# A change to a kernel

A Trainium2 kernel in raw Bass. Each change is traced through the code before it is run; then its result is given, and at the end why.

## The inputs

From the reference program:

~~~python
kernel_name = 'mk_adj_seq_d4_adj_r2_c7b231'
~~~

The reference program's inputs, by name, type and shape:

~~~text
x: float32 [128, 128, 256]
adj: int32 [128, 128, 128]
L0_gnn_Wq: float32 [256, 256]
L0_gnn_bq: float32 [256]
L0_gnn_Wk: float32 [256, 256]
L0_gnn_bk: float32 [256]
L0_gnn_Wv: float32 [256, 256]
L0_gnn_bv: float32 [256]
L0_gnn_Wo: float32 [256, 256]
L0_gnn_bo: float32 [256]
L0_gnn_gamma: float32 [256]
L0_gnn_beta: float32 [256]
L1_gnn_Wq: float32 [256, 256]
L1_gnn_Wk: float32 [256, 256]
L1_gnn_Wv: float32 [256, 256]
L1_gnn_Wo: float32 [256, 256]
L1_gnn_bo: float32 [256]
L1_gnn_gamma: float32 [256]
L1_gnn_beta: float32 [256]
L2_gnn_Wq: float32 [2, 128, 256]
L2_gnn_bq: float32 [2, 128]
L2_gnn_Wk: float32 [2, 128, 256]
L2_gnn_bk: float32 [2, 128]
L2_gnn_Wc: float32 [2, 256, 256]
L2_gnn_ln_g: float32 [2, 256]
L2_gnn_ln_b: float32 [2, 256]
L3_gnn_Wq: float32 [2, 128, 256]
L3_gnn_bq: float32 [2, 128]
L3_gnn_Wk: float32 [2, 128, 256]
L3_gnn_bk: float32 [2, 128]
L3_gnn_Wc: float32 [2, 256, 256]
L3_gnn_ln_g: float32 [2, 256]
L3_gnn_ln_b: float32 [2, 256]
~~~

## The kernel

This version passes the check below.

~~~python
from contextlib import ExitStack
import concourse.bass as bass
from concourse import mybir
F32 = mybir.dt.float32
F32R = mybir.dt.float32r
BF16 = mybir.dt.bfloat16
I32 = mybir.dt.int32
ALU = mybir.AluOpType
ACT = mybir.ActivationFunctionType
GRAPHS, N, D = 128, 128, 256
P = 128
KD = D // P
G = 2
S = 4
PASSES = GRAPHS // (G * S)
HEADS = 8
HD = D // HEADS
QUAD = P // HD
QUADS = HEADS // QUAD
LAYERS = 6
EPS = 1e-5
MASKED = 2.0**100
SCALE = [-(HD**-0.5), -(D**-0.5)] + [-(P**-0.5)] * 4
LARGEST = 3.0e38
CHUNKS = [
    [("wq0", D), ("wk0", D), ("wv0", D), ("wo0", D)],
    [("wqT1", D), ("wkT1", D), ("wvT1", D), ("wo1", D)],
    [(f"{m}{layer}", width) for layer in (2, 3) for m, width in (("wqT", P), ("wkT", P), ("wcT", D))],
    [(f"{m}{layer}", width) for layer in (4, 5) for m, width in (("wqT", P), ("wkT", P), ("wcT", D))],
]
CHUNK = KD * sum(width for _, width in CHUNKS[0])
SPLIT = {}
for _name, _width in CHUNKS[0][:3] + [("scores1", D), ("values1", D)] + CHUNKS[2] + CHUNKS[3]:
    SPLIT[_name] = (sum(KD * w for _, w in SPLIT.values()), _width)
SPLIT_COLUMNS = sum(KD * width for _, width in SPLIT.values())
ROWS = ["bv0", "bo0", "bo1"] + [f"{m}{layer}" for layer in range(LAYERS) for m in ("gamma", "beta")]
COLUMN_WIDTHS = {"bq0": KD, "bk0": KD}
COLUMN_WIDTHS |= {f"{m}{layer}": 1 for layer in range(2, LAYERS) for m in ("bq", "bk")}
COLUMNS = {name: sum(list(COLUMN_WIDTHS.values())[:n]) for n, name in enumerate(COLUMN_WIDTHS)}
COLUMN_COUNT = sum(COLUMN_WIDTHS.values())
GROUPS = PASSES * S
PERIOD = LAYERS - 1
STEP = PERIOD - 1
L0_LEAD = 12
FIRST = -L0_LEAD
LAST = PERIOD * (GROUPS - 1) + STEP * (LAYERS - 2) + 3
SLOTS = range(FIRST, LAST + 1)
def item(i):
    layer = 1 if i % PERIOD == 0 else LAYERS - i % PERIOD
    group = (i - STEP * (layer - 1)) // PERIOD
    return (layer, group) if 0 <= group < GROUPS else None
def due(i, lead):
    group, rest = divmod(i + lead, PERIOD)
    return group if rest == 0 and 0 <= group < GROUPS else None
ITEMS = [i for i in SLOTS if item(i)]
NTH = {i: n for n, i in enumerate(ITEMS)}
def after(i):
    return NTH[i] + 1
NORMS = [n for i in SLOTS for n in ([("item", i - 2)] if item(i - 2) else []) +
         ([("group", due(i, 2))] if due(i, 2) is not None else [])]
NORM_AT = {n: at for at, n in enumerate(NORMS)}
def layer_and_group(norm):
    kind, which = norm
    return (0, which) if kind == "group" else item(which)
def late_values(i):
    return i % PERIOD == STEP
def source_of(i):
    layer, group = item(i)
    return ("group", group) if layer == 1 else ("item", i - STEP)
KEPT = [i for i in ITEMS if item(i)[0] > 1]
KEPT_AT = {i: at for at, i in enumerate(KEPT)}
def after_unit(group, j):
    return group * QUAD + j + 1
def gnn_stack(nc: bass.Bass, x_in, xT_in, adj_in, w_in, rows_in, cols_in, eye_in, out):
    ctx = ExitStack()
    def sb(name, shape, dtype=F32):
        return ctx.enter_context(nc.sbuf_tensor(name, [P] + shape, dtype))
    def sem(name):
        return ctx.enter_context(nc.semaphore(name))
    def bank(name):
        return ctx.enter_context(nc.psum_tensor(name, [P, 512], F32))
    with ctx:
        w_hi = sb("w_hi", [SPLIT_COLUMNS], F32R)
        w_lo = sb("w_lo", [SPLIT_COLUMNS], F32R)
        wo0 = sb("wo0", [KD, D])
        rows = sb("rows", [len(ROWS), D])
        cols = sb("cols", [COLUMN_COUNT])
        eye = sb("eye", [P])
        eye16 = sb("eye16", [P], BF16)
        late_weights = sb("late_weights", [CHUNK])
        LOADS = 2
        x0 = sb("x0", [LOADS, G, D])
        x0T = sb("x0T", [LOADS, KD, G, N])
        adj = sb("adj", [LOADS, G, N], I32)
        x0T_hi = sb("x0T_hi", [LOADS, KD, G, N], F32R)
        x0T_lo = sb("x0T_lo", [LOADS, KD, G, N], F32R)
        q0T = sb("q0T", [KD, G, N])
        k0T = sb("k0T", [KD, G, N])
        v0 = sb("v0", [LOADS, G, D])
        probs0 = sb("probs0", [QUAD, G, QUADS, N])
        probs0T = sb("probs0T", [QUAD, G, QUADS, N])
        headsT = sb("headsT", [QUADS, G, N])
        negmax0 = sb("negmax0", [QUAD, G, QUADS])
        total0 = sb("total0", [QUAD, G, QUADS])
        rtotal0 = sb("rtotal0", [QUAD, G, QUADS])
        HELD = 6
        mask = sb("mask", [HELD, G, N], BF16)
        valid = sb("valid", [HELD, G])
        rvalid = sb("rvalid", [HELD, G])
        x = sb("x", [HELD, G, D])
        RING = 2
        xT_hi = sb("xT_hi", [RING, KD, G, N], F32R)
        xT_lo = sb("xT_lo", [RING, KD, G, N], F32R)
        xT = sb("xT", [KD, G, N])
        qT = sb("qT", [KD, G, N])
        kT = sb("kT", [G, N])
        v = sb("v", [RING, G, D])
        probs = sb("probs", [RING, G, N])
        probsT = sb("probsT", [RING, G, N])
        SMALL = 4
        negmax = sb("negmax", [SMALL, G])
        total = sb("total", [SMALL, G])
        rtotal = sb("rtotal", [SMALL, G])
        YS = 4
        y = sb("y", [YS, G, D])
        bn = sb("bn", [YS, G, 6])
        mv = sb("mv", [YS, G, 2])
        var_eps = sb("var_eps", [YS, G])
        rstd = sb("rstd", [YS, G])
        minus_half = sb("minus_half", [G])
        STORES = 2
        x_out = sb("x_out", [STORES, G, D])
        score_bank = bank("score_bank")
        context_bank = bank("context_bank")
        qk_bank = bank("qk_bank")
        value_bank = bank("value_bank")
        unit_bank = [bank(f"unit_bank{j}") for j in range(QUAD)]
        v0_bank, q0_bank, k0_bank, join_bank = unit_bank
        heads_bank = v0_bank
        first_loaded = sem("first_loaded")
        rest_loaded = sem("rest_loaded")
        later_loaded = [sem(f"chunk{chunk}_loaded") for chunk in (2, 3)]
        x0T_loaded = [sem(f"x0T_loaded{ring}") for ring in range(LOADS)]
        x0_loaded = [sem(f"x0_loaded{ring}") for ring in range(LOADS)]
        adj_loaded = [sem(f"adj_loaded{ring}") for ring in range(LOADS)]
        stored = [sem(f"stored{ring}") for ring in range(STORES)]
        consts_ready = sem("consts_ready")
        w0_hi_ready = sem("w0_hi_ready")
        w0_lo_ready = sem("w0_lo_ready")
        wo0_ready = sem("wo0_ready")
        eye16_ready = sem("eye16_ready")
        fused_in_psum = sem("fused_in_psum")
        w1_hi_ready = sem("w1_hi_ready")
        w1_lo_ready = sem("w1_lo_ready")
        later_hi_ready = sem("later_hi_ready")
        later_lo_ready = sem("later_lo_ready")
        x0T_hi_ready = sem("x0T_hi_ready")
        x0T_lo_ready = sem("x0T_lo_ready")
        q0_in_psum = sem("q0_in_psum")
        q0_ready = sem("q0_ready")
        k0_in_psum = sem("k0_in_psum")
        k0_ready = sem("k0_ready")
        v0_in_psum = sem("v0_in_psum")
        v0_ready = sem("v0_ready")
        scores0_in_psum = sem("scores0_in_psum")
        negmax0_ready = sem("negmax0_ready")
        exp0_ready = sem("exp0_ready")
        rtotal0_ready = sem("rtotal0_ready")
        probs0_ready = sem("probs0_ready")
        probs0T_in_psum = sem("probs0T_in_psum")
        probs0T_ready = sem("probs0T_ready")
        headsT_in_psum = sem("headsT_in_psum")
        headsT_ready = sem("headsT_ready")
        join_in_psum = sem("join_in_psum")
        residual0_ready = sem("residual0_ready")
        mask_ready = sem("mask_ready")
        valid_ready = sem("valid_ready")
        xT_in_psum = sem("xT_in_psum")
        xT_hi_ready = sem("xT_hi_ready")
        xT_ready = sem("xT_ready")
        xT_lo_ready = sem("xT_lo_ready")
        qk_in_psum = sem("qk_in_psum")
        qk_ready = sem("qk_ready")
        v_in_psum = sem("v_in_psum")
        v_ready = sem("v_ready")
        scores_in_psum = sem("scores_in_psum")
        negmax_ready = sem("negmax_ready")
        exp_ready = sem("exp_ready")
        rtotal_ready = sem("rtotal_ready")
        kept_ready = sem("kept_ready")
        probsT_in_psum = sem("probsT_in_psum")
        probsT_ready = sem("probsT_ready")
        context_in_psum = sem("context_in_psum")
        y_ready = sem("y_ready")
        stats_ready = sem("stats_ready")
        minus_half_ready = sem("minus_half_ready")
        var_eps_ready = sem("var_eps_ready")
        rstd_ready = sem("rstd_ready")
        z_ready = sem("z_ready")
        zg_ready = sem("zg_ready")
        x_ready = sem("x_ready")
        dve_step = sem("dve_step")
        def split(which, name, kd, lo=0, hi=None):
            at, width = SPLIT[name]
            return which[:, at + kd * width + lo:at + kd * width + (width if hi is None else hi)]
        def row_of_each(name):
            return rows[:, ROWS.index(name):ROWS.index(name) + 1, :].to_broadcast([P, G, D])
        def col(name, ft=0):
            return cols[:, COLUMNS[name] + ft:COLUMNS[name] + ft + 1]
        def by_graph(psum, width):
            return psum[:, 0:G * width].rearrange("p (g n) -> p g n", g=G)
        def flat(t):
            return t.rearrange("p g n -> p (g n)")
        def flat3(t):
            return t.rearrange("p k g n -> p (k g n)")
        def flat_unit(t):
            return t.rearrange("p g q n -> p (g q n)")
        def staged(chunk):
            if chunk == 0:
                return probs0T.ap().rearrange("p j g q n -> p (j g q n)")
            if chunk == 1:
                return probs0.ap().rearrange("p j g q n -> p (j g q n)")
            if chunk == 2:
                return x[:, HELD - 4:].rearrange("p s g d -> p (s g d)")
            return late_weights[:, :]
        def raw(name, kd, lo=0, hi=None):
            for chunk, members in enumerate(CHUNKS):
                at = 0
                for member, width in members:
                    if member == name:
                        return staged(chunk)[:, at + kd * width + lo:at + kd * width + (hi or width)]
                    at += KD * width
        first_columns = KD * 3 * D
        fused_at = [SPLIT["scores1"][0], SPLIT["values1"][0]]
        fused_bank = [score_bank, context_bank]
        later_at = [SPLIT["wqT2"][0], SPLIT["wqT4"][0]]
        def ring(i):
            return NTH[i] % RING
        def small(i):
            return NTH[i] % SMALL
        def held(i):
            return item(i)[1] % HELD
        block = ctx.enter_context(nc.Block())
        @block.sync
        def _(sp):
            def load_chunk(chunk, semaphore):
                sp.dma_start(staged(chunk), w_in[:, chunk * CHUNK:(chunk + 1) * CHUNK]).then_inc(semaphore, 16)
            def load_x0T(group):
                r = group % LOADS
                sp.dma_start(x0T[:, r], xT_in[group // S][:, group % S]).then_inc(x0T_loaded[r], 16)
            def load_x0(group):
                r = group % LOADS
                sp.dma_start(x0[:, r], x_in[group // S][:, group % S]).then_inc(x0_loaded[r], 16)
            def load_adj(group):
                r = group % LOADS
                sp.dma_start(adj[:, r], adj_in[group // S][:, group % S]).then_inc(adj_loaded[r], 16)
            def store(group):
                sp.wait_ge(x_ready, NORM_AT["item", PERIOD * group + STEP * (LAYERS - 2)] + 1)
                sp.dma_start(out[group // S][:, group % S], x_out[:, group % STORES]).then_inc(stored[group % STORES], 16)
            sp.dma_start(cols[:, :], cols_in).then_inc(first_loaded, 16)
            load_chunk(0, first_loaded)
            load_x0T(0)
            load_chunk(1, rest_loaded)
            sp.dma_start(rows[:, :, :], rows_in.partition_broadcast(P)).then_inc(rest_loaded, 16)
            sp.dma_start(eye[:, :], eye_in).then_inc(rest_loaded, 16)
            load_adj(0)
            load_x0T(1)
            load_chunk(2, later_loaded[0])
            load_x0(0)
            load_chunk(3, later_loaded[1])
            load_adj(1)
            load_x0(1)
            for i in SLOTS:
                if (group := due(i, 12)) is not None and group + LOADS < GROUPS:
                    sp.wait_ge(x0T_lo_ready, group + 1)
                    load_x0T(group + LOADS)
                if (group := due(i, 8)) is not None and group + LOADS < GROUPS:
                    sp.wait_ge(mask_ready, group + 1)
                    load_adj(group + LOADS)
                if (group := due(i, 2)) is not None and group + LOADS < GROUPS:
                    sp.wait_ge(y_ready, G * (NORM_AT["group", group] + 1))
                    load_x0(group + LOADS)
                if item(i - 2) and item(i - 2)[0] == LAYERS - 1:
                    store(item(i - 2)[1])
            for ring_stored in stored:
                sp.wait_ge(ring_stored, 16 * GROUPS // STORES)
        @block.tensor
        def _(pe):
            def project(psum, hi, lo, parts):
                for n, (name, at) in enumerate(parts):
                    halves = ((w_lo, hi), (w_hi, hi), (w_hi, lo))
                    for kd in range(KD):
                        for w, xT_half in halves:
                            mm = pe.matmul(psum[:, n * G * N:(n + 1) * G * N], split(w, name, kd, at, at + P),
                                           flat(xT_half[:, kd]), start=kd == 0 and w is w_lo,
                                           stop=kd == KD - 1 and xT_half is lo)
                return mm
            def values(psum, hi, lo, name, g):
                for kd in range(KD):
                    for w, xT_half in ((w_lo, hi), (w_hi, hi), (w_hi, lo)):
                        mm = pe.matmul(psum[:, g * D:(g + 1) * D], xT_half[:, kd, g], split(w, name, kd),
                                       start=kd == 0 and w is w_lo, stop=kd == KD - 1 and xT_half is lo)
                return mm
            def project_v0(group):
                r = group % LOADS
                pe.wait_ge(x0T_lo_ready, group + 1)
                if group > 0:
                    pe.wait_ge(probs0T_ready, after_unit(group - 1, 0))
                for g in range(G):
                    mm = values(v0_bank, x0T_hi[:, r], x0T_lo[:, r], "wv0", g)
                mm.then_inc(v0_in_psum, 1)
            def project_q0(group):
                r = group % LOADS
                if group > 0:
                    pe.wait_ge(probs0T_ready, after_unit(group - 1, 1))
                project(q0_bank, x0T_hi[:, r], x0T_lo[:, r], [("wq0", 0), ("wq0", P)]).then_inc(q0_in_psum, 1)
            def project_k0(group):
                r = group % LOADS
                if group > 0:
                    pe.wait_ge(probs0T_ready, after_unit(group - 1, 2))
                project(k0_bank, x0T_hi[:, r], x0T_lo[:, r], [("wk0", 0), ("wk0", P)]).then_inc(k0_in_psum, 1)
            def score0(group):
                pe.wait_ge(v0_ready, group + 1)
                pe.wait_ge(q0_ready, group + 1)
                pe.wait_ge(k0_ready, group + 1)
                if group > 0:
                    pe.wait_ge(headsT_ready, group)
                    pe.wait_ge(y_ready, G * (NORM_AT["group", group - 1] + 1))
                pe.wait_ge(mask_ready, group + 1)
                for j in range(QUAD):
                    pe.matmul(unit_bank[j][:, :], eye16[:, :],
                              mask[:, group % HELD].unsqueeze(2).to_broadcast([P, G, QUADS, N]),
                              start=True, stop=False)
                for g in range(G):
                    for quad in range(QUADS):
                        for j in range(QUAD):
                            r = j * HD
                            mm = pe.matmul(unit_bank[j][:, (g * QUADS + quad) * N:(g * QUADS + quad + 1) * N],
                                           q0T[r:r + HD, quad, g], k0T[r:r + HD, quad, g], start=False,
                                           stop=g == G - 1 and quad == QUADS - 1,
                                           tile_position=(r, 0))
                mm.then_inc(scores0_in_psum, 1)
            def transpose_probs0(group, j):
                pe.wait_ge(probs0_ready, after_unit(group, j))
                for g in range(G):
                    for quad in range(QUADS):
                        t = pe.transpose(unit_bank[j][:, (g * QUADS + quad) * N:(g * QUADS + quad + 1) * N],
                                         probs0[:, j, g, quad], eye[:, :])
                t.then_inc(probs0T_in_psum, 1)
            def heads0(group):
                pe.wait_ge(probs0T_ready, after_unit(group, QUAD - 1))
                pe.wait_ge(v0_ready, min(group + 2, GROUPS))
                for g in range(G):
                    for quad in range(QUADS):
                        for j in range(QUAD):
                            r, head = j * HD, quad * QUAD + j
                            mm = pe.matmul(heads_bank[r:r + HD, (quad * G + g) * N:(quad * G + g + 1) * N],
                                           v0[:, group % LOADS, g, head * HD:(head + 1) * HD], probs0T[:, j, g, quad],
                                           start=True, stop=True, tile_position=(0, r))
                mm.then_inc(headsT_in_psum, 1)
            def join_heads(group):
                pe.wait_ge(headsT_ready, group + 1)
                for g in range(G):
                    for kd in range(KD):
                        mm = pe.matmul(join_bank[:, g * D:(g + 1) * D], headsT[:, kd, g], wo0[:, kd],
                                       start=kd == 0, stop=kd == KD - 1)
                mm.then_inc(join_in_psum, 1)
            def fuse_layer1():
                pe.wait_ge(rest_loaded, 48)
                for psum, left, right in zip(fused_bank, ("wqT1", "wvT1"), ("wkT1", "wo1")):
                    for ft in range(KD):
                        for kd in range(KD):
                            mm = pe.matmul(psum[:, ft * D:(ft + 1) * D], raw(left, kd, ft * P, ft * P + P),
                                           raw(right, kd), start=kd == 0, stop=kd == KD - 1)
                    mm.then_inc(fused_in_psum, 1)
            def transpose_x(i):
                layer, group = item(i)
                pe.wait_ge(x_ready, NORM_AT[source_of(i)] + 1)
                if NTH[i] > 0:
                    pe.wait_ge(qk_ready, NTH[i])
                for kd in range(KD):
                    for g in range(G):
                        t = pe.transpose(qk_bank[:, (kd * G + g) * N:(kd * G + g + 1) * N],
                                         x[:, group % HELD, g, kd * P:(kd + 1) * P], eye[:, :])
                t.then_inc(xT_in_psum, 1)
            def project_qk(i):
                layer, group = item(i)
                parts = [("scores1", 0), ("scores1", P)] if layer == 1 else [(f"wqT{layer}", 0), (f"wkT{layer}", 0)]
                pe.wait_ge(xT_lo_ready, after(i))
                project(qk_bank, xT_hi[:, ring(i)], xT_lo[:, ring(i)], parts).then_inc(qk_in_psum, 1)
            def project_v(i, g):
                layer, group = item(i)
                if g == 0 and NTH[i] > 0:
                    pe.wait_ge(v_ready, NTH[i])
                mm = values(value_bank, xT_hi[:, ring(i)], xT_lo[:, ring(i)],
                            "values1" if layer == 1 else f"wcT{layer}", g)
                if g == G - 1:
                    mm.then_inc(v_in_psum, 1)
            def score(i):
                layer, group = item(i)
                pe.wait_ge(qk_ready, after(i))
                if NTH[i] > 0:
                    pe.wait_ge(probsT_ready, NTH[i])
                pe.matmul(score_bank[:, 0:G * N], eye16[:, :], flat(mask[:, group % HELD]), start=True, stop=False)
                for g in range(G):
                    if layer == 1:
                        for kd in range(KD):
                            mm = pe.matmul(score_bank[:, g * N:(g + 1) * N], qT[:, kd, g], xT[:, kd, g],
                                           start=False, stop=g == G - 1 and kd == KD - 1)
                    else:
                        mm = pe.matmul(score_bank[:, g * N:(g + 1) * N], qT[:, 0, g], kT[:, g],
                                       start=False, stop=g == G - 1)
                mm.then_inc(scores_in_psum, 1)
            def transpose_probs(i):
                pe.wait_ge(exp_ready, after(i))
                for g in range(G):
                    t = pe.transpose(score_bank[:, g * N:(g + 1) * N], probs[:, ring(i), g], eye[:, :])
                t.then_inc(probsT_in_psum, 1)
            def context(i):
                pe.wait_ge(probsT_ready, after(i))
                pe.wait_ge(v_ready, after(i))
                if NTH[i] > 0:
                    pe.wait_ge(y_ready, G * (NORM_AT["item", ITEMS[NTH[i] - 1]] + 1))
                for g in range(G):
                    mm = pe.matmul(context_bank[:, g * D:(g + 1) * D], probsT[:, ring(i), g], v[:, ring(i), g],
                                   start=True, stop=True)
                mm.then_inc(context_in_psum, 1)
            pe.wait_ge(w0_lo_ready, 1)
            pe.wait_ge(eye16_ready, 1)
            for i in SLOTS:
                if i == 0:
                    pe.wait_ge(w1_lo_ready, 2)
                if i in (STEP, 3 * STEP):
                    pe.wait_ge(later_lo_ready, 1 if i == STEP else 2)
                if item(i - 1):
                    score(i - 1)
                if item(i - 1) and late_values(i - 1):
                    project_v(i - 1, 1)
                if (group := due(i, 6)) is not None:
                    score0(group)
                if (group := due(i, 4)) is not None:
                    transpose_probs0(group, 1)
                if (group := due(i, 8)) is not None:
                    project_q0(group)
                if (group := due(i, 7)) is not None:
                    project_k0(group)
                if item(i - 2):
                    context(i - 2)
                if item(i):
                    project_qk(i)
                if (group := due(i, 9)) is not None:
                    project_v0(group)
                if (group := due(i, 3)) is not None:
                    transpose_probs0(group, 3)
                if (group := due(i, 2)) is not None:
                    join_heads(group)
                if item(i - 1):
                    transpose_probs(i - 1)
                if item(i):
                    project_v(i, 0)
                if item(i) and not late_values(i):
                    project_v(i, 1)
                if (group := due(i, 5)) is not None:
                    transpose_probs0(group, 0)
                if (group := due(i, 4)) is not None:
                    transpose_probs0(group, 2)
                if (group := due(i, 3)) is not None:
                    heads0(group)
                if item(i + 1):
                    transpose_x(i + 1)
                if i == -7:
                    fuse_layer1()
        @block.scalar
        def _(act):
            act.preload_act_table_set("natural_log_exp_and_others")
            def split_x0T(group):
                r = group % LOADS
                act.wait_ge(x0T_loaded[r], 16 * (group // LOADS + 1))
                act.copy(flat3(x0T_hi[:, r]), flat3(x0T[:, r])).then_inc(x0T_hi_ready, 1)
            def move_q0(group):
                act.wait_ge(q0_in_psum, group + 1)
                for ft in range(KD):
                    m = act.activation(flat(q0T[:, ft]), q0_bank[:, ft * G * N:(ft + 1) * G * N], ACT.Identity,
                                       bias=col("bq0", ft), scale=SCALE[0])
                m.then_inc(q0_ready, 1)
            def move_k0(group):
                act.wait_ge(k0_in_psum, group + 1)
                for ft in range(KD):
                    m = act.activation(flat(k0T[:, ft]), k0_bank[:, ft * G * N:(ft + 1) * G * N], ACT.Identity,
                                       bias=col("bk0", ft))
                m.then_inc(k0_ready, 1)
            def exp0(group, j):
                act.wait_ge(negmax0_ready, after_unit(group, j))
                for g in range(G):
                    for quad in range(QUADS):
                        at = (g * QUADS + quad) * N
                        e = act.activation(probs0[:, j, g, quad], unit_bank[j][:, at:at + N], ACT.Exp, scale=-1.0,
                                           bias=negmax0[:, j, g, quad:quad + 1],
                                           accum_out=total0[:, j, g, quad:quad + 1])
                e.then_inc(exp0_ready, 1)
            def move_probs0T(group, j):
                act.wait_ge(probs0T_in_psum, after_unit(group, j))
                act.copy(flat_unit(probs0T[:, j]), unit_bank[j][:, :]).then_inc(probs0T_ready, 1)
            def move_headsT(group):
                act.wait_ge(headsT_in_psum, group + 1)
                act.copy(flat3(headsT[:, :]), heads_bank[:, :]).then_inc(headsT_ready, 1)
            def split_hi(i):
                layer, group = item(i)
                act.wait_ge(xT_in_psum, after(i))
                if NTH[i] >= RING:
                    act.wait_ge(v_in_psum, after(i) - RING)
                act.copy(flat3(xT_hi[:, ring(i)]), qk_bank[:, :]).then_inc(xT_hi_ready, 1)
                if layer == 1:
                    act.copy(flat3(xT[:, :]), qk_bank[:, :]).then_inc(xT_ready, 1)
            def move_qk(i):
                layer, group = item(i)
                act.wait_ge(qk_in_psum, after(i))
                if layer == 1:
                    m = act.activation(flat3(qT[:, :]), qk_bank[:, :], ACT.Copy, scale=SCALE[1])
                else:
                    act.activation(flat(qT[:, 0]), qk_bank[:, 0:G * N], ACT.Identity, bias=col(f"bq{layer}"),
                                   scale=SCALE[layer])
                    m = act.activation(flat(kT[:, :]), qk_bank[:, G * N:2 * G * N], ACT.Identity,
                                       bias=col(f"bk{layer}"))
                m.then_inc(qk_ready, 1)
            def move_v(i):
                act.wait_ge(v_in_psum, after(i))
                act.copy(flat(v[:, ring(i)]), value_bank[:, :]).then_inc(v_ready, 1)
            def softmax(i):
                act.wait_ge(negmax_ready, after(i))
                for g in range(G):
                    e = act.activation(probs[:, ring(i), g], score_bank[:, g * N:(g + 1) * N], ACT.Exp, scale=-1.0,
                                       bias=negmax[:, small(i), g:g + 1], accum_out=total[:, small(i), g:g + 1])
                e.then_inc(exp_ready, 1)
            def move_probsT(i):
                act.wait_ge(probsT_in_psum, after(i))
                act.copy(flat(probsT[:, ring(i)]), score_bank[:, 0:G * N]).then_inc(probsT_ready, 1)
            act.wait_ge(first_loaded, 32)
            act.copy(w_hi[:, 0:first_columns], staged(0)[:, 0:first_columns]).then_inc(w0_hi_ready, 1)
            for kd in range(KD):
                m = act.copy(wo0[:, kd], raw("wo0", kd))
            m.then_inc(wo0_ready, 1)
            def split_fused(n):
                act.wait_ge(fused_in_psum, n + 1)
                act.copy(w_hi[:, fused_at[n]:fused_at[n] + KD * D], fused_bank[n][:, :]).then_inc(w1_hi_ready, 1)
            def split_later(n):
                act.wait_ge(later_loaded[n], 16)
                act.copy(w_hi[:, later_at[n]:later_at[n] + CHUNK], staged(2 + n)).then_inc(later_hi_ready, 1)
            act.wait_ge(consts_ready, 1)
            for i in SLOTS:
                if item(i):
                    split_hi(i)
                if item(i - 1) and item(i - 1)[0] != 1 and not late_values(i - 1):
                    move_v(i - 1)
                if (group := due(i, 4)) is not None:
                    move_probs0T(group, 0)
                if (group := due(i, 3)) is not None:
                    move_probs0T(group, 2)
                if (group := due(i, 2)) is not None:
                    move_headsT(group)
                if (group := due(i, 12)) is not None:
                    split_x0T(group)
                if item(i - 1):
                    softmax(i - 1)
                if item(i - 1) and late_values(i - 1):
                    move_v(i - 1)
                if (group := due(i, 6)) is not None:
                    exp0(group, 0)
                if (group := due(i, 5)) is not None:
                    exp0(group, 2)
                if (group := due(i, 4)) is not None:
                    move_probs0T(group, 1)
                    exp0(group, 3)
                if (group := due(i, 8)) is not None:
                    move_q0(group)
                if (group := due(i, 7)) is not None:
                    move_k0(group)
                if item(i):
                    move_qk(i)
                if item(i - 1):
                    move_probsT(i - 1)
                if (group := due(i, 6)) is not None:
                    exp0(group, 1)
                if (group := due(i, 3)) is not None:
                    move_probs0T(group, 3)
                if i == -7:
                    split_fused(0)
                    split_fused(1)
                if i in (-5, -4):
                    split_later(i + 5)
        @block.vector
        def _(dve):
            steps = [0]
            def note(instruction):
                steps[0] += 1
                instruction.then_inc(dve_step, 1)
                return steps[0]
            def split_weight(at, columns, source):
                return dve.tensor_tensor(w_lo[:, at:at + columns], source, w_hi[:, at:at + columns].bitcast(F32),
                                         ALU.subtract)
            def move_v0(group):
                dve.wait_ge(v0_in_psum, group + 1)
                dve.tensor_tensor(v0[:, group % LOADS], by_graph(v0_bank, D), row_of_each("bv0"),
                                  ALU.add).then_inc(v0_ready, 1)
            def make_mask(group):
                r = group % LOADS
                dve.wait_ge(adj_loaded[r], 16 * (group // LOADS + 1))
                dve.tensor_scalar(mask[:, group % HELD], adj[:, r], 0.0, MASKED, ALU.is_equal,
                                  ALU.mult).then_inc(mask_ready, 1)
            def row_max0(group, j):
                dve.wait_ge(scores0_in_psum, group + 1)
                dve.tensor_reduce(negmax0[:, j].rearrange("p g q -> p (g q)"),
                                  unit_bank[j][:, :].rearrange("p (t n) -> p t n", n=N),
                                  mybir.AxisListType.X, ALU.min).then_inc(negmax0_ready, 1)
            def find_valid(group):
                h = group % HELD
                dve.wait_ge(negmax0_ready, after_unit(group, 0))
                done = note(dve.tensor_scalar(valid[:, h], negmax0[:, 0, :, 0], 0.5 * MASKED, None, ALU.is_lt))
                dve.wait_ge(dve_step, done)
                dve.reciprocal(rvalid[:, h], valid[:, h]).then_inc(valid_ready, 1)
            def reciprocal0(group, j):
                dve.wait_ge(exp0_ready, after_unit(group, j))
                dve.reciprocal(rtotal0[:, j], total0[:, j]).then_inc(rtotal0_ready, 1)
            def reciprocal_total(i):
                dve.wait_ge(exp_ready, after(i))
                dve.reciprocal(rtotal[:, small(i)], total[:, small(i)]).then_inc(rtotal_ready, 1)
            def split_lo(i):
                layer, group = item(i)
                if layer == 1:
                    dve.wait_ge(xT_ready, group + 1)
                else:
                    dve.wait_ge(xT_hi_ready, after(i))
                dve.tensor_tensor(flat3(xT_lo[:, ring(i)]), qk_bank[:, :], flat3(xT_hi[:, ring(i)]).bitcast(F32),
                                  ALU.subtract).then_inc(xT_lo_ready, 1)
            def row_max(i):
                dve.wait_ge(scores_in_psum, after(i))
                dve.tensor_reduce(negmax[:, small(i)], by_graph(score_bank, N), mybir.AxisListType.X,
                                  ALU.min).then_inc(negmax_ready, 1)
            def move_v1(i):
                dve.wait_ge(v_in_psum, after(i))
                dve.tensor_tensor(v[:, ring(i)], by_graph(value_bank, D), row_of_each("bo1"),
                                  ALU.add).then_inc(v_ready, 1)
            def add_residual(norm):
                layer, group = layer_and_group(norm)
                at = NORM_AT[norm]
                r = at % YS
                if layer == 0:
                    dve.wait_ge(join_in_psum, group + 1)
                    dve.wait_ge(residual0_ready, group + 1)
                    dve.wait_ge(valid_ready, group + 1)
                    psum, factor, kept = join_bank, rvalid[:, group % HELD], x0[:, group % LOADS]
                else:
                    dve.wait_ge(context_in_psum, after(norm[1]))
                    if layer == 1:
                        dve.wait_ge(rtotal_ready, after(norm[1]))
                    else:
                        dve.wait_ge(kept_ready, KEPT_AT[norm[1]] + 1)
                    psum, factor, kept = context_bank, rtotal[:, small(norm[1])], x[:, group % HELD]
                if at >= YS:
                    dve.wait_ge(zg_ready, at - YS + 1)
                for g in range(G):
                    dve.scalar_tensor_tensor(y[:, r, g], psum[:, g * D:(g + 1) * D], factor[:, g:g + 1],
                                             kept[:, g], ALU.mult, ALU.add).then_inc(y_ready, 1)
            def statistics(norm):
                at = NORM_AT[norm]
                r = at % YS
                for g in range(G):
                    dve.wait_ge(y_ready, at * G + g + 1)
                    last = note(dve.bn_stats(bn[:, r, g], y[:, r, g]))
                for g in range(G):
                    dve.wait_ge(dve_step, last - (G - 1) + g)
                    m = dve.bn_aggr(mv[:, r, g], bn[:, r, g])
                m.then_inc(stats_ready, 1)
            def normalise(norm):
                at = NORM_AT[norm]
                r = at % YS
                dve.wait_ge(rstd_ready, at + 1)
                for g in range(G):
                    m = dve.tensor_scalar(y[:, r, g], y[:, r, g], mv[:, r, g, 0:1], rstd[:, r, g:g + 1],
                                          ALU.subtract, ALU.mult)
                m.then_inc(z_ready, 1)
            dve.wait_ge(first_loaded, 32)
            for layer in range(2, LAYERS):
                dve.tensor_scalar(col(f"bq{layer}"), col(f"bq{layer}"), SCALE[layer], None, ALU.mult)
            for ft in range(KD):
                m = dve.tensor_scalar(col("bq0", ft), col("bq0", ft), SCALE[0], None, ALU.mult)
                if ft == KD - 1:
                    m.then_inc(consts_ready, 1)
            dve.wait_ge(w0_hi_ready, 1)
            split_weight(0, first_columns, staged(0)[:, 0:first_columns]).then_inc(w0_lo_ready, 1)
            dve.wait_ge(rest_loaded, 48)
            dve.tensor_copy(eye16[:, :], eye[:, :]).then_inc(eye16_ready, 1)
            dve.wait_ge(wo0_ready, 1)
            for i in SLOTS:
                if item(i - 1):
                    row_max(i - 1)
                if item(i):
                    split_lo(i)
                if (group := due(i, 6)) is not None:
                    row_max0(group, 0)
                if (group := due(i, 5)) is not None:
                    reciprocal0(group, 0)
                    row_max0(group, 2)
                    reciprocal0(group, 1)
                if (group := due(i, 4)) is not None:
                    reciprocal0(group, 2)
                if item(i - 1) and item(i - 1)[0] == 1:
                    move_v1(i - 1)
                if item(i - 2):
                    add_residual(("item", i - 2))
                    statistics(("item", i - 2))
                if item(i - 1):
                    reciprocal_total(i - 1)
                if (group := due(i, 6)) is not None:
                    row_max0(group, 1)
                if (group := due(i, 5)) is not None:
                    row_max0(group, 3)
                if (group := due(i, 9)) is not None:
                    move_v0(group)
                if (group := due(i, 4)) is not None:
                    find_valid(group)
                    reciprocal0(group, 3)
                if (group := due(i, 8)) is not None:
                    make_mask(group)
                if item(i - 2):
                    normalise(("item", i - 2))
                if (group := due(i, 2)) is not None:
                    add_residual(("group", group))
                    statistics(("group", group))
                    normalise(("group", group))
                if i == -7:
                    for n in range(2):
                        dve.wait_ge(w1_hi_ready, n + 1)
                        split_weight(fused_at[n], KD * D, fused_bank[n][:, :]).then_inc(w1_lo_ready, 1)
        @block.gpsimd
        def _(pool):
            def split_x0T(group):
                r = group % LOADS
                pool.wait_ge(x0T_hi_ready, group + 1)
                pool.tensor_tensor(flat3(x0T_lo[:, r]), flat3(x0T[:, r]), flat3(x0T_hi[:, r]).bitcast(F32),
                                   ALU.subtract).then_inc(x0T_lo_ready, 1)
            def make_residual0(group):
                r = group % LOADS
                pool.wait_ge(x0_loaded[r], 16 * (group // LOADS + 1))
                pool.tensor_tensor(x0[:, r], x0[:, r], row_of_each("bo0"), ALU.add).then_inc(residual0_ready, 1)
            def keep_valid(i):
                if item(i)[0] > 1:
                    pool.wait_ge(rtotal_ready, after(i))
                    pool.tensor_tensor(rtotal[:, small(i)], rtotal[:, small(i)], valid[:, held(i)],
                                       ALU.mult).then_inc(kept_ready, 1)
            def find_rstd(norm):
                at = NORM_AT[norm]
                r = at % YS
                pool.wait_ge(stats_ready, at + 1)
                pool.tensor_scalar(var_eps[:, r], mv[:, r, :, 1], EPS, None, ALU.add).then_inc(var_eps_ready, 1)
                pool.wait_ge(var_eps_ready, at + 1)
                pool.tensor_tensor(rstd[:, r], var_eps[:, r], minus_half[:, :], ALU.pow).then_inc(rstd_ready, 1)
            def normalise_probs0(group, j):
                pool.wait_ge(rtotal0_ready, after_unit(group, j))
                for g in range(G):
                    m = pool.tensor_tensor(probs0[:, j, g], probs0[:, j, g],
                                           rtotal0[:, j, g].unsqueeze(2).to_broadcast([P, QUADS, N]), ALU.mult)
                m.then_inc(probs0_ready, 1)
            def scale_and_shift(norm):
                layer, group = layer_and_group(norm)
                r = NORM_AT[norm] % YS
                if layer == LAYERS - 1:
                    new = x_out[:, group % STORES]
                    if group >= STORES:
                        pool.wait_ge(stored[group % STORES], 16 * (group // STORES))
                else:
                    new = x[:, group % HELD]
                pool.wait_ge(z_ready, NORM_AT[norm] + 1)
                pool.tensor_tensor(new, y[:, r], row_of_each(f"gamma{layer}"), ALU.mult).then_inc(zg_ready, 1)
                pool.wait_ge(zg_ready, NORM_AT[norm] + 1)
                pool.tensor_tensor(new, new, row_of_each(f"beta{layer}"), ALU.add).then_inc(x_ready, 1)
            def split_later(n):
                pool.wait_ge(later_hi_ready, n + 1)
                at = later_at[n]
                pool.tensor_tensor(w_lo[:, at:at + CHUNK], staged(2 + n), w_hi[:, at:at + CHUNK].bitcast(F32),
                                   ALU.subtract).then_inc(later_lo_ready, 1)
            pool.memset(minus_half[:, :], -0.5).then_inc(minus_half_ready, 1)
            pool.wait_ge(minus_half_ready, 1)
            for i in SLOTS:
                if (group := due(i, 5)) is not None:
                    normalise_probs0(group, 0)
                    normalise_probs0(group, 1)
                if (group := due(i, 4)) is not None:
                    normalise_probs0(group, 2)
                if (group := due(i, 3)) is not None:
                    normalise_probs0(group, 3)
                    make_residual0(group)
                if (group := due(i, 12)) is not None:
                    split_x0T(group)
                if item(i - 2):
                    find_rstd(("item", i - 2))
                if item(i - 1):
                    keep_valid(i - 1)
                if item(i - 2):
                    scale_and_shift(("item", i - 2))
                if (group := due(i, 2)) is not None:
                    find_rstd(("group", group))
                    scale_and_shift(("group", group))
                if i == FIRST:
                    pool.wait_ge(rest_loaded, 48)
                if i in (-4, -3):
                    split_later(i + 4)
def kernel(**inputs):
    import numpy as np
    import concourse.bacc as bacc
    from concourse.bass_utils import run_bass_kernel_spmd
    a = {name: np.asarray(value) for name, value in inputs.items()}
    x = a["x"].reshape(PASSES, S, G, N, D)
    rows_of = {"bv0": a["L0_gnn_bv"], "bo0": a["L0_gnn_bo"], "bo1": a["L1_gnn_bo"]}
    parity = np.arange(P) // HD % 2
    cols_of = {"bq0": a["L0_gnn_bq"], "bk0": a["L0_gnn_bk"],
               "head_scale": np.concatenate([SCALE[0] * (parity == n) for n in range(2)]).astype(np.float32)}
    weights_of = {f"w{m}0": a[f"L0_gnn_W{m}"] for m in "qkvo"}
    weights_of |= {f"w{m}T1": a[f"L1_gnn_W{m}"].T for m in "qkv"} | {"wo1": a["L1_gnn_Wo"]}
    for layer in range(2):
        rows_of[f"gamma{layer}"], rows_of[f"beta{layer}"] = a[f"L{layer}_gnn_gamma"], a[f"L{layer}_gnn_beta"]
    for layer in range(2, LAYERS):
        name, k = f"L{2 + (layer - 2) // 2}_gnn_", (layer - 2) % 2
        rows_of[f"gamma{layer}"], rows_of[f"beta{layer}"] = a[name + "ln_g"][k], a[name + "ln_b"][k]
        cols_of[f"bq{layer}"], cols_of[f"bk{layer}"] = a[name + "bq"][k], a[name + "bk"][k]
        for m in "qkc":
            weights_of[f"w{m}T{layer}"] = a[name + f"W{m}"][k].T
    cols_of |= {f"{m}{layer}": rows_of[f"{m}{layer}"] for layer in range(LAYERS - 1) for m in ("gamma", "beta")}
    arrays = {
        "x_in": x.transpose(0, 3, 1, 2, 4),
        "xT_in": x.reshape(PASSES, S, G, N, KD, P).transpose(0, 5, 1, 4, 2, 3),
        "adj_in": a["adj"].reshape(PASSES, S, G, N, N).transpose(0, 3, 1, 2, 4),
        "w_in": np.concatenate([weights_of[n].reshape(KD, P, width).transpose(1, 0, 2).reshape(P, KD * width)
                                for chunk in CHUNKS for n, width in chunk], axis=1),
        "rows_in": np.stack([rows_of[n] for n in ROWS]),
        "cols_in": np.concatenate([cols_of[n].reshape(-1, P).T for n in COLUMNS], axis=1),
        "eye_in": np.eye(P, dtype=np.float32),
    }
    arrays = {name: np.ascontiguousarray(value) for name, value in arrays.items()}
    nc = bacc.Bacc("TRN2", target_bir_lowering=False, num_devices=1)
    args = [nc.dram_tensor(name, value.shape, mybir.dt.from_np(value.dtype), kind="ExternalInput").ap()
            for name, value in arrays.items()]
    out = nc.dram_tensor("out", (PASSES, N, S, G, D), F32, kind="ExternalOutput").ap()
    gnn_stack(nc, *args, out)
    r = run_bass_kernel_spmd(nc, [arrays], core_ids=[0])
    return r.results[0]["out"].transpose(0, 2, 3, 1, 4).reshape(GRAPHS, N, D)
~~~

## The check

Each version is built for the chip and then run in the instruction-level simulator with its race detector on. The run must end, and the outputs must be finite and agree with the reference within bounds. A version can fail by a data race, a semaphore race, a deadlock, NaN or inf, wrong values, a read of memory that it has not written, or a refusal by the build. The simulator fills memory that was never written with NaN and refuses most reads of bytes that still belong to an earlier tile.

## Change 1, to the kernel above

~~~diff
--- before.py
+++ after.py
@@ -387,6 +387,8 @@
                 layer, group = item(i)
                 parts = [("scores1", 0), ("scores1", P)] if layer == 1 else [(f"wqT{layer}", 0), (f"wkT{layer}", 0)]
                 pe.wait_ge(xT_lo_ready, after(i))
+                if layer == 1:
+                    pe.wait_ge(xT_ready, group + 1)
                 project(qk_bank, xT_hi[:, ring(i)], xT_lo[:, ring(i)], parts).then_inc(qk_in_psum, 1)
             def project_v(i, g):
                 layer, group = item(i)
@@ -625,11 +627,7 @@
                 dve.wait_ge(exp_ready, after(i))
                 dve.reciprocal(rtotal[:, small(i)], total[:, small(i)]).then_inc(rtotal_ready, 1)
             def split_lo(i):
-                layer, group = item(i)
-                if layer == 1:
-                    dve.wait_ge(xT_ready, group + 1)
-                else:
-                    dve.wait_ge(xT_hi_ready, after(i))
+                dve.wait_ge(xT_hi_ready, after(i))
                 dve.tensor_tensor(flat3(xT_lo[:, ring(i)]), qk_bank[:, :], flat3(xT_hi[:, ring(i)]).bitcast(F32),
                                   ALU.subtract).then_inc(xT_lo_ready, 1)
             def row_max(i):
@@ -761,19 +759,21 @@
                     m = pool.tensor_tensor(probs0[:, j, g], probs0[:, j, g],
                                            rtotal0[:, j, g].unsqueeze(2).to_broadcast([P, QUADS, N]), ALU.mult)
                 m.then_inc(probs0_ready, 1)
-            def scale_and_shift(norm):
+            def result(norm):
                 layer, group = layer_and_group(norm)
-                r = NORM_AT[norm] % YS
-                if layer == LAYERS - 1:
-                    new = x_out[:, group % STORES]
-                    if group >= STORES:
-                        pool.wait_ge(stored[group % STORES], 16 * (group // STORES))
-                else:
-                    new = x[:, group % HELD]
+                return x_out[:, group % STORES] if layer == LAYERS - 1 else x[:, group % HELD]
+            def scale(norm):
+                layer, group = layer_and_group(norm)
+                if layer == LAYERS - 1 and group >= STORES:
+                    pool.wait_ge(stored[group % STORES], 16 * (group // STORES))
                 pool.wait_ge(z_ready, NORM_AT[norm] + 1)
-                pool.tensor_tensor(new, y[:, r], row_of_each(f"gamma{layer}"), ALU.mult).then_inc(zg_ready, 1)
+                pool.tensor_tensor(result(norm), y[:, NORM_AT[norm] % YS], row_of_each(f"gamma{layer}"),
+                                   ALU.mult).then_inc(zg_ready, 1)
+            def shift(norm):
+                layer, group = layer_and_group(norm)
                 pool.wait_ge(zg_ready, NORM_AT[norm] + 1)
-                pool.tensor_tensor(new, new, row_of_each(f"beta{layer}"), ALU.add).then_inc(x_ready, 1)
+                pool.tensor_tensor(result(norm), result(norm), row_of_each(f"beta{layer}"),
+                                   ALU.add).then_inc(x_ready, 1)
             def split_later(n):
                 pool.wait_ge(later_hi_ready, n + 1)
                 at = later_at[n]
@@ -797,10 +797,14 @@
                 if item(i - 1):
                     keep_valid(i - 1)
                 if item(i - 2):
-                    scale_and_shift(("item", i - 2))
+                    scale(("item", i - 2))
                 if (group := due(i, 2)) is not None:
                     find_rstd(("group", group))
-                    scale_and_shift(("group", group))
+                if item(i - 2):
+                    shift(("item", i - 2))
+                if (group := due(i, 2)) is not None:
+                    scale(("group", group))
+                    shift(("group", group))
                 if i == FIRST:
                     pool.wait_ge(rest_loaded, 48)
                 if i in (-4, -3):
~~~

### Trace

1. The hunks in order.
 - `project_qk` (PE): adds `pe.wait_ge(xT_ready, group + 1)` for layer 1. It touches `xT_ready` and the overwrite of `qk_bank`.
 - `split_lo` (DVE): the layer-1 wait becomes `xT_hi_ready` in place of `xT_ready`. It touches `qk_bank`, `xT_hi` and `xT_lo`.
 - `scale_and_shift` (Pool) becomes `result`, `scale` and `shift`. They touch `y`, `x`, `x_out`, `zg_ready`, `x_ready`, `stored` and `z_ready`.
 - Pool slot loop: scale(item), find_rstd(group), shift(item), scale(group), shift(group).

2. Counts of the new PE wait. `xT_ready` is incremented once per layer-1 item, by ACT. Layer-1 items are i = 0, 5, 10, ..., with groups 0, 1, 2, .... Item 0 waits for 1 and item 5 waits for 2. The last one, i = 75 (GROUPS = 128/8*4 = 64, so in fact i = 315), waits for 64. ACT runs `split_hi(i)` first in slot i, so the increment does not depend on this PE wait.

3. Is `qk_bank` still protected from the projection? `project_qk` waits `xT_lo_ready` (DVE's read is complete, and through it the first ACT copy) and now `xT_ready` (the second ACT copy is complete). The later `score(i)` reads `xT[:, kd, g]` behind that wait on the same PE queue. Removing DVE's wait leaves no unordered write to the bank and no unordered read of `xT`.

4. Does `split_lo` have its data? It reads `qk_bank`, and `xT_hi[:, ring(i)]` written by the first ACT copy. `xT_hi_ready` is incremented once for every item, so `after(i)` is the exact count: item 0 is NTH 0 and waits for 1. ACT has already waited `v_in_psum` at `after(i) - RING` before reusing the ring slot, so writing `xT_lo` is safe too. The data dependency closes.

5. Who else touches `qk_bank` while DVE reads it? ACT in layer 1 runs:
 `act.copy(flat3(xT_hi[:, ring(i)]), qk_bank[:, :]).then_inc(xT_hi_ready, 1)`
 `act.copy(flat3(xT[:, :]), qk_bank[:, :]).then_inc(xT_ready, 1)`
 The first copy's completion increments `xT_hi_ready`, which releases DVE. The second copy follows on ACT with no wait between. DVE's `tensor_tensor(..., qk_bank[:, :], ...)` now waits only for the first copy. Both instructions read all 512 columns on all 128 partitions, which is one bank and four quadrants.

6. Is there another edge that separates them? From the second ACT copy, the only signal is `xT_ready`, and its only waiter is now PE in `project_qk`. DVE waits on nothing after that copy before `split_lo`. In the other direction, ACT's second copy waits for nothing from DVE. In slot 0 there is no `item(-1)`, so DVE does no `row_max` first and its own first instruction is `split_lo(0)`. It can be already waiting when the first copy ends. At i = 5 and later, `row_max(i - 1)` comes ahead, but it only delays DVE and creates no order against ACT's copy.

7. Is a read against a read harmless? For the bytes it is, as neither writes. For PSUM it is not. The Trainium skill's PSUM page states that two engines on the same bank and quadrant at once raise a collision, ScalarE read with VectorE read included, and that colliding reads mostly return wrong data. The hardware does not stall one of them, so software must order the pair.

8. How long can they overlap? ACT's copy covers 512 fp32 columns at one element per cycle per lane, roughly 0.4 µs plus a fixed part. DVE's two-input read of 512 columns from PSUM lasts about 0.5 µs or more. Both start on the end of the same instruction, so with DVE idle in front of `split_lo(0)` the windows overlap for most of their length.

9. Do the other banks already share readers in that way? `score_bank`: `softmax` waits `negmax_ready` from DVE's `row_max`. Unit banks: `exp0` waits `negmax0_ready`. `value_bank`: `move_v1` for layer 1 and `move_v` otherwise, never both for one item. Fused banks: DVE waits `w1_hi_ready` n+1, while ACT's next copy reads the other bank. The ACT and DVE accesses checked here are ordered bank by bank; the changed pair is the exception.

10. Pool reorder: can shift(item) deadlock behind find_rstd(group)? due(i, 2) holds at i = 3 mod 5, so item i - 2 is 1 mod 5, which is layer 5, writing `x_out`. At i = 18, the item is 16 (layer 5, group 0) and the group is 4. find_rstd waits for `stats_ready` from DVE's add_residual(group), which follows normalise(item 16). That needs `rstd_ready` for item 16, issued on Pool earlier. It also needs `join_in_psum`. PE reaches `join_heads` in slot 18 after `project_qk(18)`, whose transpose_x ran in slot 17 and needs the item 14 norm, from slot 16. Nothing there waits for shift(item 16).
 SP's `store(0)` waits for that `x_ready`, but SP's preceding `load_x0` waits only for `y_ready` of the group. No cycle.

11. Pool counts: `zg_ready` and `x_ready` are incremented item first and then group, as in `NORMS`. So shift(item) sees its own count, and scale(group) comes later. In between, find_rstd uses only `var_eps` and `rstd` slot `at % 4`, a neighbouring slot. Early slots such as i = -2 have no item, and the order degenerates to rstd, scale, shift.
 The `stored` wait stays before the write to `x_out`; group 2 waits for 16 on ring 0. The y slot is released by `zg_ready` when `scale` has read it, and `shift` never reads y. This half closes.

12. Weighing: the Pool reordering holds. The new PE wait holds and protects both the bank's overwrite and `xT`. What remains is ACT's second copy and DVE's `split_lo`, both reading `qk_bank` with no semaphore between them, first met at item 0 and again at every layer-1 item. Values and liveness are otherwise sound. The forecast is a PSUM bank conflict on `qk_bank`. The remaining doubt is whether the race detector counts two reads of one bank.

Verdict before the run: it fails with a data race (chance of passing: 23 in 100).

### Result

The version failed with a data race.

~~~text
PsumBankConflict: PSUM bank conflict (core 0): DVE READ(qk_bank) and the earlier Activation READ(qk_bank) both use PSUM bank 2, partitions 0-31, and nothing orders them: the earlier instruction is Activation instruction #49 and engine DVE is only synchronized with Activation instructions through #48.
Prior Instruction I-22218 : ACT TensorCopy out=[dt.float32@xT_set:[[512, 128], [1, 512]]] in=[dt.float32@qk_bank_set:[[512, 128], [1, 512]]]  update:S[xT_ready]++1
Current Instruction I-28687 : DVE TensorTensor wait:S[xT_hi_ready]>=1 out=[dt.float32r@xT_lo_set:[[1024, 128], [1, 512]]] in=[dt.float32@qk_bank_set:[[512, 128], [1, 512]], dt.float32@xT_hi_set:[[1024, 128], [1, 512]]] op=AluOpType.subtract  update:S[xT_lo_ready]++1
~~~

## Trying a fix

Steps 5, 6 and 12 hold. DVE waits `xT_hi_ready` 1, ACT #48, but bank 2's other reader is ACT #49, the `xT` copy signalling `xT_ready`. The pair needs an edge; making #49 wait for `xT_lo_ready` keeps DVE's earlier release.

~~~diff
--- before.py
+++ after.py
@@ -514,4 +514,5 @@
                 act.copy(flat3(xT_hi[:, ring(i)]), qk_bank[:, :]).then_inc(xT_hi_ready, 1)
                 if layer == 1:
+                    act.wait_ge(xT_lo_ready, after(i))
                     act.copy(flat3(xT[:, :]), qk_bank[:, :]).then_inc(xT_ready, 1)
             def move_qk(i):
~~~

The two reads of `qk_bank` become ordered, DVE first, and PE's `xT_ready` wait still holds back the projection. Item 0 waits for 1, the count its own `split_lo` gives. The new risk is a cycle: before `split_lo(i)` DVE needs `score(i - 1)`, whose ACT inputs come from slot i - 1, so none appears. A fault hidden in the Pool reordering remains possible but unlikely. Chance of passing: 92 in 100.

The patched version passed the check.

The run confirms that ordering the two reads of `qk_bank` clears the report and that the added ACT wait closes no cycle in the simulator; the patched version was not run on a chip. The patch cures the fault. For layer 1, ACT's `xT` copy and the ACT work after it now wait for `split_lo`. Having `split_lo` wait for `xT_ready` in layer 1 would also mend it, but it would take back the earlier release of DVE that the change made.

## Why change 1 failed

The rule that decides the case is in the Trainium skill's page on PSUM: two engines may not use one bank and quadrant at once, reads against reads included. By that page a chip would raise `PSUM_COLLISION` and mostly return wrong data wherever the reads overlap (not run). Before the change, `dve.wait_ge(xT_ready, group + 1)` in `split_lo` kept DVE's read behind both ACT copies.

The trace in hindsight. The forecast was right, and for the real cause. Steps 5 and 6 decided it.

Step 2's "The last one, i = 75" is false: 64 groups put the last layer-1 item at 315, which the same sentence then gives. Step 10 takes `stats_ready` from DVE's `add_residual`; the code increments it in `statistics`, which DVE runs right after, so the step's conclusion stands. Step 11's "uses only `var_eps` and `rstd`" is too narrow: `find_rstd` also reads `mv` and `minus_half`. It touches neither `y` nor `x` nor `x_out`, so the reordering still holds.

Step 12 left open whether the race detector counts two reads of one bank; the message settles that it does. The patched version keeps the Pool reordering and the new PE wait, and it passed, which agrees with steps 10 to 12 on both. Step 8's overlap is a timing estimate from the skill (not run).

To carry over. When a wait moves from one engine to another, check whether it also kept the first engine off a PSUM bank that a further instruction of the producer still reads; reads by ScalarE and VectorE that share a bank and a quadrant need an order too.
